# A change to a kernel

A Trainium2 kernel in raw Bass. Each change is traced through the code before it is run; then its result is given, and at the end why.

## The inputs

The reference program's inputs, by name, type and shape:

~~~text
x: float32 [4, 256, 128]
ctx_768: float32 [4, 512, 96]
L0_xattn_Wq: float32 [128, 512]
L0_xattn_Wk: float32 [96, 512]
L0_xattn_Wv: float32 [96, 512]
L0_xattn_Wo: float32 [512, 128]
L0_xattn_bo: float32 [128]
L0_ffn_w1: float32 [128, 512]
L0_ffn_b1: float32 [512]
L0_ffn_w2: float32 [512, 128]
L0_ffn_b2: float32 [128]
L1_xattn_Wq: float32 [128, 128]
L1_xattn_bq: float32 [128]
L1_xattn_Wk: float32 [96, 128]
L1_xattn_bk: float32 [128]
L1_xattn_Wv: float32 [96, 128]
L1_xattn_bv: float32 [128]
L1_xattn_W1: float32 [128, 256]
L1_xattn_b1: float32 [256]
L1_xattn_W2: float32 [256, 128]
L1_xattn_b2: float32 [128]
L1_ffn_Wg: float32 [128, 8]
L1_ffn_W1: float32 [8, 128, 512]
L1_ffn_W2: float32 [8, 512, 128]
L1_ffn_W3: float32 [8, 128, 512]
~~~

## The kernel

This version passes the check below. Parts that the changes do not touch are left out, as marked.

~~~python
from contextlib import ExitStack
import concourse.bass as bass
from concourse import mybir
ALU = mybir.AluOpType
ACT = mybir.ActivationFunctionType
F32 = mybir.dt.float32
F16 = mybir.dt.float16
AX_X = mybir.AxisListType.X
P = 128
B = 4
S = 256
T = 2
C = 512
CD = 96
KT = C // P
H0, DH0 = 8, 64
H1, DH1 = 16, 8
M0 = H0 * DH0 // P
FF = 4
E = 8
MAGIC = 12582912.0
FIX = 256.0
STEP = 64
BREAK = STEP * MAGIC
EPS = 1e-5
SEL0 = 64
SEL1 = 96
VW = DH1 + 1
PLACES = {
    0: {"max": (1.5, 1.0), "sum": 1.38, "av": (-0.38, 0.96), "f_ln": -0.65, "f_xn": 0.92, "f_xT": 1.2,
        "up0": (1.4, 0.13), "round": 1.57, "floor": 2.0, "nodes": 2.17, "slope": 3.0, "interp": 3.5, "ident": 3.7,
        "down0": 4.26, "q1_ln": 4.45, "q1_xn": 4.74, "q1_xT": 5.3, "q1": 6.29, "k1": 2.03, "bounce": 5.87,
        "sT": 4.02, "oT": (5.14, 0.74), "aT": (5.76, 0.9), "y0": (6.08, 1.12), "v0": (3.6, 1.0),
        "k0": (2.01, 0.41), "q0_ln": -0.27, "q0_xn": 1.32, "q0_xT": 1.04, "q0": (1.92, 0.5), "v1": 5.11,
        "zeros": 3.67, "init": (1.0, 2.0), "rows": 0.84},
    1: {"max": (2.4, 1.01), "av": (0.3, 1.0), "f_ln": 0.18, "f_xn": 1.29, "f_xT": 1.39, "up0": (1.87, 0.4),
        "round": 2.76, "floor": 2.8, "nodes": 3.39, "slope": 4.4, "interp": 5.2, "ident": 5.69, "down0": 5.86,
        "q1_ln": 8.4, "q1_xn": 9.17, "q1_xT": 10.0, "q1": 11, "k1": 9.53, "bounce": 11.61, "sT": 4.1,
        "oT": (4.64, 2.0), "aT": (6.0, 2.0), "y0": (7.3, 2.0), "oT1": (4.52, 0.7), "aT1": 6.54, "h1": 8.28,
        "y1": 9.07, "v1": 5.94, "stage": (0.62, 1.9), "split": (0.6, 1.9), "ex_ln": (11.14, 1.0),
        "ex_xn": (12.57, 1.0), "ex_xT": (12.68, 1.0), "logits": (14.14, 1.0), "route": 16.14, "rows": 2.43},
}
SHIFTED = {
    (0, 'init'): (0.81, 2.0), (0, 'k0'): (3.3, 0.6), (0, 'max'): (3.9, 0.65), (0, 'q0'): (6.4, 0.5),
    (0, 'q0_xT'): 5.8, (0, 'q0_xn'): 5.08, (0, 'rows'): 0.26, (0, 'v0'): (7.61, 0.7), (1, 'av'): (-0.19, 1.0),
    (1, 'k0'): (2.01, 0.61), (1, 'max'): (1.87, 1.0), (1, 'q0'): (1.33, 0.5), (2, 'down0'): 4.35,
    (2, 'f_ln'): 0.02, (2, 'interp'): 3.48, (2, 'q1'): 5.66, (2, 'slope'): 2.71, (2, 'sum'): 2.35,
    (2, 'v0'): (3.6, 1.02), (3, 'av'): (-0.45, 0.96), (3, 'nodes'): 2.58, (3, 'oT'): (5.14, 0.71), (3, 'sT'): 3.68,
    (3, 'v1'): 5.23, (4, 'av'): (0.05, 1.0), (4, 'bounce'): 12.04, (4, 'down0'): 7.55, (4, 'f_ln'): 1.46,
    (4, 'f_xT'): 2.5, (4, 'f_xn'): 2.1, (4, 'floor'): 3.9, (4, 'ident'): 6.9, (4, 'interp'): 6.3,
    (4, 'nodes'): 4.19, (4, 'oT'): (5.0, 1.99), (4, 'round'): 3.55, (4, 'rows'): 2.08, (4, 'slope'): 5.5,
    (4, 'up0'): (2.97, 0.4), (5, 'down0'): 6.46, (5, 'f_xT'): 1.72, (5, 'oT1'): (4.69, 0.7),
    (5, 'split'): (-0.81, 1.9), (5, 'stage'): (0.5, 2.08), (5, 'y1'): 8.94, (6, 'aT1'): 6.21, (6, 'h1'): 7.87,
    (6, 'max'): (2.62, 1.01), (6, 'oT1'): (4.19, 0.7), (6, 'y1'): 8.74, (7, 'ex_ln'): (11.42, 1.0)}
def schedule():
    placed = []
    def put(it, place, *step):
        heads = H0 if it < B else H1
        if place >= heads:
            it, place = it + 1, place - heads
        placed.append((it, place, len(placed), step))
    first = [("init", 0), ("warm", 10), ("ln", "q0", 0), ("split_w", 0), ("cT", 0), ("warm", 6), ("xn", "q0", 0), ("k0", 0, 0), ("warm", 4), ("xT", "q0", 0), ("k0", 0, 1), ("k0", 0, 2), ("k0", 0, 3),
             ("q0", 0, 0), ("q0", 0, 1), ("stack0", 0), ("split_w", 1), ("cT", 1), ("ln", "q0", 1), ("v0", 0, 0), ("v0", 0, 1), ("xn", "q0", 1), ("init", 1),
             ("v0", 0, 2), ("v0", 0, 3), ("cT", 2), ("cT", 3), ("xT", "q0", 1),
             ("max", 0, 0, 0), ("k0", 1, 0), ("max", 0, 0, 1), ("k0", 1, 1), ("max", 0, 0, 2), ("k0", 1, 2), ("max", 0, 0, 3), ("rows", 0, 0, 0)]
    for what in first:
        put(-1, 0, *what)
    for n, h in enumerate(range(4, H0)):
        put(0, 0.5 + 0.6 * n, "max", 0, 0, h)
    put(0, 3.1, "rows", 0, 0, 1)
    put(0, 0.1, "k0", 1, 3)
    for i in range(2):
        put(0, 0.7 + 0.6 * i, "q0", 1, i)
    for it in range(2 * B):
        layer, b = it // B, it % B
        heads = H0 if layer == 0 else H1
        at = PLACES[layer]
        def step(name, *what, n=0):
            place = SHIFTED.get((it, name), at[name])
            put(it, place if not isinstance(place, tuple) else place[0] + n * place[1], *what)
        nxt = (layer, b + 1) if b + 1 < B else (1, 0) if layer == 0 else None
        if nxt:
            put(it, 1.7 if it == 0 else -0.01, "stack0" if nxt[0] == 0 else "stack1", nxt[1])
            for h in range(H0 if nxt[0] == 0 else H1):
                n = h if (nxt[0] == layer) else h / 2
                step("max", "max", *nxt, h, n=n)
                if h % 4 == 3:
                    first_max, distance = SHIFTED.get((it, "max"), at["max"])
                    put(it, first_max + n * distance + SHIFTED.get((it, "rows"), at["rows"]), "rows", *nxt, h // 4)
        for h in range(heads):
            put(it, h, "sc", layer, b, h)
            if layer == 0:
                put(it, h + SHIFTED.get((it, "sum"), at["sum"]), "sum", b, h)
        for g in range(heads // 4):
            first_chunk, distance = SHIFTED.get((it, "av"), at["av"])
            for c in range(4):
                put(it, 4 * g + 4 + first_chunk + c * distance, "av", layer, b, g, c)
        if 1 <= it <= B:
            step("sT", "sT", it - 1)
# ... lines 100 to 153 left out
        for chunk, kind in ((11, "ln"), (13, "xn"), (15, "xT")):
# ... lines 155 to 172 left out
def project1(put, b):
    for i in range(T):
        put("oT1", i, "oT1", b, i)
    put("aT1", 0, "aT1", b)
    put("h1", 0, "h1", b)
    put("y1", 0, "y1", b)
def tokens(put, b, n):
    put("ex_ln", n, "ln", "ex", b)
    put("ex_xn", n, "xn", "ex", b)
    put("ex_xT", n, "xT", "ex", b)
    put("logits", n, "logits", b)
def build(nc, t, out):
    ctx = ExitStack()
    with ctx:
        def sb(name, shape, dt=F32):
            return ctx.enter_context(nc.sbuf_tensor(name, shape, dt))
        def sem(name):
            return ctx.enter_context(nc.semaphore(name))
        def sems(name, n):
            return [sem(f"{name}{i}") for i in range(n)]
        ident = sb("ident", [P, P])
        x_sb = sb("x_sb", [P, B * T, P])
        cT = sb("cT", [CD, 2, B * C], F16)
        wc = sb("wc", [CD, 2, 2 * H0 * DH0 + 2 * P], F16)
        wq0 = sb("wq0", [P, H0 * DH0])
# ... lines 198 to 212 left out
        f1b2 = sb("f1b2", [P, P])
        region = sb("region", [P, 24576], F16)
        kA = region[:, 0:8192].rearrange("p (b h k) -> p b h k", b=2, h=H0)
        kB = region[:, 8192:16384].rearrange("p (b h k) -> p b h k", b=2, h=H0)
        qA = region[:, 16384:20480].rearrange("p (b h k) -> p b h k", b=2, h=H0)
        qB = region[:, 20480:24576].rearrange("p (b h k) -> p b h k", b=2, h=H0)
        ew = [region[:, 8192 * i:8192 * (i + 1)].rearrange("p (s e n) -> p s e n", s=2, e=E) for i in range(3)]
        kS = sb("kS", [P, 2, H1, C], F16)
        qS = sb("qS", [P, 2, H1, S], F16)
        kx = sb("kx", [P, 2, M0, C], F16)
        qx = sb("qx", [P, 2, M0, S], F16)
        v0 = sb("v0", [P, 2, KT, H0 * DH0])
        VR = VW * H1 + 32 - VW
        v1 = v0[:, 0, :, :].rearrange("p k n -> p (k n)")[:, 0:2 * KT * VR].rearrange("p (b k n) -> p b k n", b=2, k=KT)
        stage = v0[:, 1, 0:2, :]
        probs = sb("probs", [P, 8, KT * S])
        raw = probs[:, 0:2, :].rearrange("p a b -> p (a b)")[:, 0:B * KT * CD].rearrange("p (c d) -> p c d", d=CD)
        wc_in = probs[0:CD, 2:4, :].rearrange("p a b -> p (a b)")[:, 0:2 * H0 * DH0 + 2 * P]
        xn = sb("xn", [P, 2, T, P])
        xT = sb("xT", [P, 2, S])
        xh = qS[:, 0, 0:8, :].rearrange("p h n -> p (h n)").rearrange("p (s n) -> p s n", s=2)
        cmp_ = kS[:, 0, 0:4, :].rearrange("p h n -> p (h n)").bitcast(F32).rearrange("p (s t e f) -> p s t e f", s=2, t=B * T, e=E)
        mx = sb("mx", [P, 2, T, H1])
        stats = sb("stats", [P, T, 6])
        meanvar = sb("meanvar", [P, 2, T, 2])
        veps = sb("veps", [P, 2, T])
        rstd = sb("rstd", [P, 2, T])
        mhalf = sb("mhalf", [P, T])
        euler = sb("euler", [P, 1])
        ones = sb("ones", [P, 32])
        node_bias = sb("node_bias", [P, 2])
        osb = sb("osb", [P, 4, S])
        ssb = sb("ssb", [P, 2, S])
        rden = sb("rden", [P, T, H1])
        a0 = sb("a0", [P, M0 * P])
        aT = sb("aT", [P, M0 * P])
        ytmp = sb("ytmp", [P, T, P])
        lg = kS[:, 0, 4:6, :].rearrange("p h n -> p (h n)").bitcast(F32).rearrange("p (i t e) -> p i t e", i=8, t=B * T)
        gs = sb("gs", [P, 4, B * T])
        tri = sb("tri", [P, E, E])
        comb = sb("comb", [P, B * T, E])
        fixed = [v.rearrange("p (i n) -> p i n", n=FF * S) for v in (
            kS[:, 1, :, :].rearrange("p h n -> p (h n)").bitcast(F32), region[:, 16384:24576].bitcast(F32))]
        warm_in = qx[:, 0, 0:2, :].rearrange("p m n -> p (m n)")
        psums = sb("psums", [P, 4, S])
        mrow = sb("mrow", [4, S], F16)
        sg = probs[:, 0, :].rearrange("p (a b) -> p a b", a=2)
        hp = probs[:, 1, :].rearrange("p (a b) -> p a b", a=2)
        hh = probs[:, 2:6, :].bitcast(F16).rearrange("p (b s) (f n) -> p b s f n", b=2, f=FF)
        p_sc = ctx.enter_context(nc.psum_tensor("p_sc", [P, 2, 512], F32))
        p_o = ctx.enter_context(nc.psum_tensor("p_o", [P, 2, 512], F32))
        p_misc = ctx.enter_context(nc.psum_tensor("p_misc", [P, 4, 512], F32))
        dk = nc.dram_tensor("k_scratch", (B, P, 2, C), F16).ap()
        dq = nc.dram_tensor("q_scratch", (B, P, 2, S), F16).ap()
        ld_x, ld_c = sems("ld_x", 2), sems("ld_c", 2)
# ... lines 268 to 275 left out
        misc_free = sems("misc_free", 4)
        ln_var, ln_rstd, ln_xn = sem("ln_var"), sem("ln_rstd"), sem("ln_xn")
        k_hi, q_hi = sem("k_hi"), sem("q_hi")
        k_stacked, q_stacked = sem("k_stacked"), sem("q_stacked")
# ... lines 280 to 290 left out
        order = schedule()
        norms = [tuple(at) for kind, *at in order if kind == "ln"]
        misc = {}
        ring = {"short": False, 0: 0, 1: 0, 2: 0, 3: 0}
        def misc_take(pe, key):
            bank = len(misc) % 4 if not ring["short"] else 2 + len(misc) % 2
            ring[bank] += 1
            use = ring[bank]
            if use > 1:
                pe.wait_ge(misc_free[bank], use - 1)
            misc[key] = (bank, use)
            return p_misc[:, bank, :], misc_full[bank]
        def misc_wait(eng, key):
            bank, use = misc[key]
            eng.wait_ge(misc_full[bank], use)
            return p_misc[:, bank, :], misc_free[bank]
        def misc_done(eng, key):
            bank, use = misc[key]
            eng.wait_ge(misc_free[bank], use)
        block = ctx.enter_context(nc.Block())
        def head_number(layer, b, h):
            return b * H0 + h if layer == 0 else B * H0 + b * H1 + h
        def group_number(layer, b, g):
            return b * 2 + g if layer == 0 else B * 2 + b * 4 + g
        @block.tensor
        def _(pe):
            def transposes(key, parts):
                ps, full = misc_take(pe, key)
                at = 0
                for src in parts:
                    k, m = src.shape
                    last = pe.transpose(ps[0:m, at:at + k], src, ident[0:k, 0:k])
                    at += k
                last.then_inc(full, 1)
            def context(b):
                if b < 2:
                    pe.wait_ge(ld_c[b], 16)
                if b == 0:
                    pe.wait_ge(const_pe, 1)
                transposes(("cT", b), [raw[:, b * KT + i, :] for i in range(KT)])
            def warm(n):
                pe.wait_ge(warm_set, 1)
                for _ in range(n):
                    pe.matmul(p_o[:, 1, :], warm_in[:, 0:P], warm_in, start=True, stop=True)
            def keys0(b, m):
                if b == 0 and m == 0:
                    pe.wait_ge(wc_split, 1)
                if m == 0:
                    misc_done(pe, ("cT", b))
                ps, full = misc_take(pe, ("k0", b, m))
                for i, (ws, cs) in enumerate(((0, 0), (1, 0), (0, 1))):
                    last = pe.matmul(ps, wc[:, ws, m * P:(m + 1) * P], cT[:, cs, b * C:(b + 1) * C], start=(i == 0), stop=(i == 2))
                last.then_inc(full, 1)
            def values0(b, kt):
                if b == 0 and kt == 0:
                    pe.wait_ge(wc_split, 2)
                ps, full = misc_take(pe, ("v0", b, kt))
                for i, (cs, ws) in enumerate(((0, 0), (0, 1), (1, 0))):
                    last = pe.matmul(ps, cT[:, cs, b * C + kt * P:b * C + (kt + 1) * P], wc[:, ws, H0 * DH0:2 * H0 * DH0],
                                     start=(i == 0), stop=(i == 2))
                last.then_inc(full, 1)
            def xt(kind, b):
                n = norms.index((kind, b))
                pe.wait_ge(ln_xn, n + 1)
                transposes(("xT", kind, b), [xn[:, n % 2, i, :] for i in range(T)])
            def queries0(b, i):
                n = norms.index(("q0", b))
                if b == 0 and i == 0:
                    pe.wait_ge(ld_w0, 16)
                misc_done(pe, ("xT", "q0", b))
                ps, full = misc_take(pe, ("q0", b, i))
                for m in (2 * i, 2 * i + 1):
                    last = pe.matmul(ps[:, (m % 2) * S:(m % 2 + 1) * S], wq0[:, m * P:(m + 1) * P], xT[:, n % 2, :],
                                     start=True, stop=True)
                last.then_inc(full, 1)
            def maxima(layer, b, h):
                u = head_number(layer, b, h)
                if h == 0:
# ... lines 369 to 375 left out
                for i in range(T):
                    ps, full = misc_take(pe, ("max", layer, b, h, i))
                    pe.matmul(ps, q[:, i * P:(i + 1) * P], k, start=True, stop=True).then_inc(full, 1)
            def rows(layer, b, g):
                last = {misc["max", layer, b, h, i][0]: ("max", layer, b, h, i) for h in range(4 * g, 4 * g + 4) for i in range(T)}
                for key in last.values():
                    misc_done(pe, key)
                transposes(("rows", layer, b, g), [mx[:, b % 2, i, 4 * g:4 * g + 4] for i in range(T)])
# ... lines 384 to 402 left out
            def attend(layer, b, g, c):
# ... lines 404 to 425 left out
                else:
# ... lines 427 to 431 left out
                    if c == 3:
                        last.then_inc(av_done, 1)
            def sums_t(b):
                pe.wait_ge(o_free, 2 * (b + 1))
                transposes(("sT", b), [ssb[:, g, i * P:(i + 1) * P] for i in range(T) for g in range(2)])
            def heads_t(b, i):
                transposes(("oT", b, i), [osb[:, m, i * P:(i + 1) * P] for m in range(M0)])
            def heads_back(b, i):
                misc_done(pe, ("oT", b, i))
                transposes(("aT", b, i), [a0[:, m * P:(m + 1) * P] for m in range(M0)])
            def project0(b, i):
                if b == 0 and i == 0:
                    pe.wait_ge(ld_w1, 16 * 6)
                misc_done(pe, ("aT", b, i))
                ps, full = misc_take(pe, ("y0", b, i))
                for m in range(M0):
                    last = pe.matmul(ps[:, 0:P], aT[:, m * P:(m + 1) * P], wo0[:, m, :], start=(m == 0), stop=(m == M0 - 1))
                last.then_inc(full, 1)
            def up0(b, i):
                n = norms.index(("f", b))
                misc_done(pe, ("xT", "f", b))
                ps, full = misc_take(pe, ("h0", b, i))
                for f in (2 * i, 2 * i + 1):
                    last = pe.matmul(ps[:, (f % 2) * S:(f % 2 + 1) * S], f0w1[:, f * P:(f + 1) * P], xT[:, n % 2, :],
                                     start=True, stop=True)
                last.then_inc(full, 1)
            def down0(b):
                pe.wait_ge(hidden, b + 1)
                ps, full = misc_take(pe, ("z0", b))
                hid = fixed[b // 2][:, 0, :]
                for i in range(T):
                    for f in range(FF):
                        last = pe.matmul(ps[:, i * P:(i + 1) * P], hid[:, f * S + i * P:f * S + (i + 1) * P], f0w2[:, f, :],
                                         start=(f == 0), stop=(f == FF - 1))
                last.then_inc(full, 1)
            def keys1(b):
                if b == 0:
                    pe.wait_ge(ld_w2, 16 * 9)
                ps, full = misc_take(pe, ("k1", b))
                at = 2 * H0 * DH0
                for i, (ws, cs) in enumerate(((0, 0), (1, 0), (0, 1))):
                    last = pe.matmul(ps, wc[:, ws, at:at + P], cT[:, cs, b * C:(b + 1) * C], start=(i == 0), stop=(i == 2))
                last.then_inc(full, 1)
            def values1(b):
                ps, full = misc_take(pe, ("v1", b))
                at = 2 * H0 * DH0 + P
                for kt in range(KT):
                    for i, (cs, ws) in enumerate(((0, 0), (0, 1), (1, 0))):
                        last = pe.matmul(ps[:, kt * P:(kt + 1) * P], cT[:, cs, b * C + kt * P:b * C + (kt + 1) * P], wc[:, ws, at:at + P],
                                         start=(i == 0), stop=(i == 2))
                last.then_inc(full, 1)
            def queries1(b):
                n = norms.index(("q1", b))
                misc_done(pe, ("xT", "q1", b))
                ps, full = misc_take(pe, ("q1", b))
                pe.matmul(ps[:, 0:S], wq1[:, :], xT[:, n % 2, :], start=True, stop=True).then_inc(full, 1)
            def heads_t1(b, i):
                if i == 0:
                    pe.wait_ge(o_free, 2 * B + 4 * (b + 1))
                transposes(("oT1", b, i), [osb[:, g, i * P:(i + 1) * P] for g in range(4)])
            def heads_back1(b):
                misc_done(pe, ("oT1", b, 0))
                misc_done(pe, ("oT1", b, 1))
                transposes(("aT1", b), [a0[:, i * P:(i + 1) * P] for i in range(T)])
            def up1(b):
                misc_done(pe, ("aT1", b))
                ps, full = misc_take(pe, ("h1", b))
                for f in range(2):
                    last = pe.matmul(ps[:, f * S:(f + 1) * S], f1w1[:, f * P:(f + 1) * P], aT[:, 0:S], start=True, stop=True)
                last.then_inc(full, 1)
            def down1(b):
                misc_done(pe, ("h1", b))
                ps, full = misc_take(pe, ("y1", b))
                for i in range(T):
                    for f in range(2):
                        last = pe.matmul(ps[:, i * P:(i + 1) * P], ssb[:, f, i * P:(i + 1) * P], f1w2[:, f, :],
                                         start=(f == 0), stop=(f == 1))
                last.then_inc(full, 1)
            def logits(b):
                n = norms.index(("ex", b))
                misc_done(pe, ("xT", "ex", b))
                ps, full = misc_take(pe, ("logits", b))
                for i in range(T):
                    last = pe.matmul(ps[:, i * E:(i + 1) * E], xT[:, n % 2, i * P:(i + 1) * P], wg[:, :], start=True, stop=True)
                last.then_inc(full, 1)
# ... lines 517 to 554 left out
            def down_last(f):
# ... lines 556 to 564 left out
                if f == FF - 1:
                    last.then_inc(y_full, 1)
            steps = {"dn_last": down_last, "warm": warm, "cT": context, "k0": keys0, "v0": values0, "xT": xt, "q0": queries0, "max": maxima, "rows": rows, "sc": scores,
                     "av": attend, "sT": sums_t, "oT": heads_t, "aT": heads_back, "y0": project0, "up0": up0, "down0": down0,
                     "k1": keys1, "v1": values1, "q1": queries1, "oT1": heads_t1, "aT1": heads_back1, "h1": up1, "y1": down1,
                     "logits": logits, "gu": gate_up, "dn": down}
            for kind, *at in order:
                if kind in steps:
                    steps[kind](*at)
        @block.vector
        def _(dve):
            chain = [0]
            def link(ins):
                chain[0] += 1
                ins.then_inc(dve_chain, 1)
                dve.wait_ge(dve_chain, chain[0])
            def norm(kind, b):
                n = norms.index((kind, b))
                if n < 2:
                    dve.wait_ge(ld_x[n], 16)
                for i in range(T):
                    last = dve.bn_stats(stats[:, i, :], x_sb[:, b * T + i, :])
                link(last)
                for i in range(T):
                    last = dve.bn_aggr(meanvar[:, n % 2, i, :], stats[:, i, :])
                last.then_inc(ln_var, 1)
                dve.wait_ge(ln_var, n + 1)
            def normed(kind, b):
                n = norms.index((kind, b))
                dve.wait_ge(ln_rstd, n + 1)
                if n >= 2:
                    misc_done(dve, ("xT", *norms[n - 2]))
                for i in range(T):
                    last = dve.tensor_scalar(xn[:, n % 2, i, :], x_sb[:, b * T + i, :], meanvar[:, n % 2, i, 0:1],
                                             rstd[:, n % 2, i:i + 1], ALU.subtract, ALU.mult)
                last.then_inc(ln_xn, 1)
            def xt(kind, b):
                if kind == "ex":
                    dve.wait_ge(xh_hi, b + 1)
                    ps, free = misc_wait(dve, ("xT", kind, b))
                    dve.tensor_tensor(xh[:, 1, b * S:(b + 1) * S], ps[:, 0:S], xh[:, 0, b * S:(b + 1) * S], ALU.subtract).then_inc(free, 1)
            def split_w(n):
                cols = slice(0, H0 * DH0) if n == 0 else slice(H0 * DH0, None)
                dve.wait_ge(wc_hi, n + 1)
                dve.tensor_tensor(wc[:, 1, cols], wc_in[:, cols], wc[:, 0, cols], ALU.subtract).then_inc(wc_split, 1)
            def context(b):
                dve.wait_ge(c_hi, b + 1)
                ps, free = misc_wait(dve, ("cT", b))
                cols = slice(b * C, (b + 1) * C)
                dve.tensor_tensor(cT[:, 1, cols], ps[0:CD, :], cT[:, 0, cols], ALU.subtract).then_inc(free, 1)
            def keys0(b, m):
                dve.wait_ge(k_hi, b * M0 + m + 1)
                ps, free = misc_wait(dve, ("k0", b, m))
                dve.tensor_tensor(kx[:, 1, m, :], ps, kx[:, 0, m, :], ALU.subtract).then_inc(free, 1)
            def queries0(b, i):
                dve.wait_ge(q_hi, b * 2 + i + 1)
                ps, free = misc_wait(dve, ("q0", b, i))
                dve.tensor_tensor(qx[:, 1, 2 * i:2 * i + 2, :].rearrange("p m n -> p (m n)"), ps,
                                  qx[:, 0, 2 * i:2 * i + 2, :].rearrange("p m n -> p (m n)"), ALU.subtract).then_inc(free, 1)
            def maxima(layer, b, h):
                for i in range(T):
                    ps, free = misc_wait(dve, ("max", layer, b, h, i))
                    dve.tensor_reduce(mx[:, b % 2, i, h:h + 1], ps, AX_X, ALU.max).then_inc(free, 1)
            def init(n):
                if n < 2:
                    dve.memset(kB[SEL0:P, n, :, :].rearrange("p h k -> p (h k)").bitcast(F32), 0.0).then_inc(zero_kb, 1)
                    dve.memset(qB[SEL0:P, n, :, :].rearrange("p h k -> p (h k)").bitcast(F32), 0.0).then_inc(zero_kb, 1)
                    dve.wait_ge(zero_kb, 2 * n + 2)
            def rows(layer, b, g):
                heads = slice(4 * g, 4 * g + 4)
                dst = qB[SEL0:SEL0 + 4, b % 2, heads, :] if layer == 0 else qS[SEL1:SEL1 + 4, b % 2, heads, :]
                misc_done(dve, ("rows", layer, b, g))
                dve.tensor_copy(dst, mrow[:, :].unsqueeze(1).broadcast_to([4, 4, S])).then_inc(rows_set, 1)
                dve.wait_ge(rows_set, group_number(layer, b, g) + 1)
            def sums_t(b):
                ps, free = misc_wait(dve, ("sT", b))
                dve.reciprocal(rden[:, :, 0:H0], ps.rearrange("p (i h r) -> p i h r", i=T, r=32)[:, :, :, 0]).then_inc(free, 1)
                misc_done(dve, ("sT", b))
            def heads_t(b, i):
                ps, free = misc_wait(dve, ("oT", b, i))
                dve.tensor_tensor(a0[:, :].rearrange("p (h d) -> p h d", h=H0), ps.rearrange("p (h d) -> p h d", h=H0),
                                  rden[:, i, 0:H0].unsqueeze(2).broadcast_to([P, H0, DH0]), ALU.mult).then_inc(free, 1)
            def add_to_x(b, key, bias, tiles=slice(0, T)):
                ps, free = misc_wait(dve, key)
                n = tiles.stop - tiles.start
                tokens, biased = x_sb[:, b * T:(b + 1) * T, :][:, tiles, :], ytmp[:, tiles, :]
                dve.tensor_tensor(biased, ps[:, 0:n * P].rearrange("p (a b) -> p a b", a=n),
                                  bias.unsqueeze(1).broadcast_to([P, n, P]), ALU.add).then_inc(free, 1)
                misc_done(dve, key)
                link(dve.tensor_tensor(tokens, tokens, biased, ALU.add))
            def project0(b, i):
                if b == 0 and i == 0:
                    dve.wait_ge(ld_w1, 16 * 6)
                    dve.tensor_scalar(f0b1x[:, :], f0b1[:, :], FIX, None, ALU.mult).then_inc(f0b1_set, 1)
                add_to_x(b, ("y0", b, i), bo0[:, :], slice(i, i + 1))
            def rounded(b):
                N, F, G, Y1 = (fixed[b // 2][:, i, :] for i in range(4))
                for i in range(2):
                    misc_done(dve, ("h0", b, i))
                link(dve.tensor_scalar(N, N, MAGIC, MAGIC, ALU.add, ALU.subtract))
                link(dve.tensor_scalar(Y1, N, -4 * FIX, 4 * FIX - 1, ALU.max, ALU.min))
            def floor(b):
                N, F, G, Y1 = (fixed[b // 2][:, i, :] for i in range(4))
                link(dve.tensor_scalar(G, Y1, -(STEP - 1) / 2, BREAK, ALU.add, ALU.add))
                dve.scalar_tensor_tensor(F, G, BREAK, Y1, ALU.subtract, ALU.subtract).then_inc(breaks, 1)
                dve.wait_ge(breaks, b + 1)
            def slope(b):
                N, F, G, Y1 = (fixed[b // 2][:, i, :] for i in range(4))
                dve.wait_ge(nodes, 2 * (b + 1))
                link(dve.tensor_tensor(Y1, Y1, G, ALU.subtract))
                link(dve.scalar_tensor_tensor(F, F, -FIX / STEP, Y1, ALU.mult, ALU.mult))
            def interp(b):
                N, F, G, Y1 = (fixed[b // 2][:, i, :] for i in range(4))
                link(dve.scalar_tensor_tensor(G, G, FIX, F, ALU.mult, ALU.add))
            def identity(b):
                N, F, G, Y1 = (fixed[b // 2][:, i, :] for i in range(4))
                link(dve.tensor_scalar(G, G, MAGIC, MAGIC + 4 * FIX - 1, ALU.add, ALU.subtract))
                dve.scalar_tensor_tensor(N, N, 4 * FIX - 1, G, ALU.max, ALU.add).then_inc(hidden, 1)
                dve.wait_ge(hidden, b + 1)
            def add0(b):
                ps, free = misc_wait(dve, ("z0", b))
                flat = ytmp[:, :, :].rearrange("p a b -> p (a b)")
                dve.scalar_tensor_tensor(ytmp[:, :, :], ps[:, 0:T * P].rearrange("p (a b) -> p a b", a=T), 1.0 / FIX,
                                         f0b2[:, :].unsqueeze(1).broadcast_to([P, T, P]), ALU.mult, ALU.add).then_inc(free, 1)
                misc_done(dve, ("z0", b))
                link(dve.tensor_scalar(flat, flat, FIX, MAGIC, ALU.mult, ALU.add))
                link(dve.tensor_scalar(flat, flat, MAGIC, 1.0 / FIX, ALU.subtract, ALU.mult))
                link(dve.tensor_tensor(x_sb[:, b * T:(b + 1) * T, :], x_sb[:, b * T:(b + 1) * T, :], ytmp[:, :, :], ALU.add))
            def keys1(b):
                dve.wait_ge(k_hi, B * M0 + b + 1)
                ps, free = misc_wait(dve, ("k1", b))
                dve.scalar_tensor_tensor(kx[:, 1, 0, :], ps, bk1[:, 0:1], kx[:, 0, 0, :], ALU.add, ALU.subtract).then_inc(free, 1)
            def values1(b):
                ps, free = misc_wait(dve, ("v1", b))
                if b == 0:
                    dve.wait_ge(stack_init, 6)
                for kt in range(KT):
                    last = dve.tensor_tensor(v1[:, b % 2, kt, 0:VW * H1].rearrange("p (h c) -> p h c", c=VW)[:, :, 0:DH1],
                                             ps[:, kt * P:(kt + 1) * P].rearrange("p (h d) -> p h d", h=H1),
                                             bv1[:, :].rearrange("p (h d) -> p h d", h=H1), ALU.add)
                last.then_inc(free, 1)
            def queries1(b):
                dve.wait_ge(q_hi, 2 * B + b + 1)
                ps, free = misc_wait(dve, ("q1", b))
                dve.scalar_tensor_tensor(qx[:, 1, 0, :], ps[:, 0:S], bq1[:, 0:1], qx[:, 0, 0, :], ALU.add, ALU.subtract).then_inc(free, 1)
            def heads_t1(b, i):
                ps, free = misc_wait(dve, ("oT1", b, i))
                cols = ps.rearrange("p (h r) -> p h r", r=32)
                link(dve.reciprocal(rden[:, i, :], cols[:, :, DH1]))
                dve.tensor_tensor(a0[:, i * P:(i + 1) * P].rearrange("p (h d) -> p h d", h=H1), cols[:, :, 0:DH1],
                                  rden[:, i, :].unsqueeze(2).broadcast_to([P, H1, DH1]), ALU.mult).then_inc(free, 1)
            def add1(b):
                add_to_x(b, ("y1", b), f1b2[:, :])
            def logits(b):
                ps, free = misc_wait(dve, ("logits", b))
                dve.tensor_copy(lg[:, 0, b * T:(b + 1) * T, :], ps[:, 0:T * E].rearrange("p (t e) -> p t e", t=T)).then_inc(free, 1)
                misc_done(dve, ("logits", b))
            def route(half):
                NT = B * T // 2
                r = slice(half * NT, half * NT + NT)
                logit, dif = (lg[:, i, r, :] for i in range(2))
                top = gs[:, 0, r]
                def wide(v):
                    return v.unsqueeze(2).broadcast_to([P, NT, E])
                link(dve.tensor_reduce(top, logit, AX_X, ALU.max))
                dve.tensor_tensor(dif, logit, wide(top), ALU.subtract).then_inc(gate_dif, 1)
            def shares(half):
                NT = B * T // 2
                r = slice(half * NT, half * NT + NT)
                ex, prob = (lg[:, i, r, :] for i in (2, 3))
                norm_, inv = (gs[:, i, r] for i in (1, 2))
                dve.wait_ge(gate_exp, half + 1)
                link(dve.tensor_reduce(norm_, ex, AX_X, ALU.add))
                link(dve.reciprocal(inv, norm_))
                link(dve.tensor_tensor(prob, ex, inv.unsqueeze(2).broadcast_to([P, NT, E]), ALU.mult))
            def compare(half):
                NT = B * T // 2
                prob = lg[:, 3, half * NT:(half + 1) * NT, :]
                for i in range(NT):
                    this = prob[:, i, :].unsqueeze(2).broadcast_to([P, E, E])
                    other = prob[:, i, :].unsqueeze(1).broadcast_to([P, E, E])
                    dve.tensor_tensor(cmp_[:, 0, half * NT + i, :, :], other, this, ALU.is_gt)
                    last = dve.tensor_tensor(cmp_[:, 1, half * NT + i, :, :], other, this, ALU.is_equal)
                link(last)
            def rank(half):
                NT = B * T // 2
                r = slice(half * NT, half * NT + NT)
                picked = lg[:, 4, r, :]
                great, same = (cmp_[:, i, r, :, :].rearrange("p t e f -> p t (e f)") for i in range(2))
                link(dve.tensor_tensor(same, same, tri[:, :, :].rearrange("p e f -> p (e f)").unsqueeze(1).broadcast_to([P, NT, E * E]), ALU.mult))
                link(dve.tensor_tensor(great, great, same, ALU.add))
                link(dve.tensor_reduce(picked, cmp_[:, 0, r, :, :], AX_X, ALU.add))
            def best(half):
                NT = B * T // 2
                r = slice(half * NT, half * NT + NT)
                prob, picked = (lg[:, i, r, :] for i in (3, 4))
                top, norm_, inv = (gs[:, i, r] for i in range(3))
                link(dve.scalar_tensor_tensor(picked, picked, 1.5, prob, ALU.is_lt, ALU.mult))
                link(dve.tensor_reduce(top, picked, AX_X, ALU.add))
                link(dve.tensor_scalar(norm_, top, 1e-8, None, ALU.add))
                link(dve.reciprocal(inv, norm_))
                link(dve.tensor_tensor(comb[:, r, :], picked, inv.unsqueeze(2).broadcast_to([P, NT, E]), ALU.mult))
            def product(k):
                dve.wait_ge(sg_done, k + 1)
                if k >= 2:
                    dve.wait_ge(hl_done, k - 1)
                dve.tensor_tensor(hp[:, k % 2, :], sg[:, k % 2, :], p_sc[:, k % 2, :], ALU.mult).then_inc(hp_done, 1)
            def low(k):
                n, f = k // FF, k % FF
                dve.wait_ge(hh_done, k + 1)
                dve.tensor_tensor(hh[:, n % 2, 1, f, :], hp[:, k % 2, :], hh[:, n % 2, 0, f, :], ALU.subtract).then_inc(hl_done, 1)
            def mix(n):
                half, e = n // E, n % E
                dve.wait_ge(y_full, n + 1)
                if n:
                    dve.wait_ge(y_free, n)
                for i in range(4):
                    tt = half * 4 + i
                    last = dve.scalar_tensor_tensor(x_sb[:, tt, :], p_o[:, n % 2, i * P:(i + 1) * P], comb[:, tt, e:e + 1],
                                                    x_sb[:, tt, :], ALU.mult, ALU.add)
                last.then_inc(y_free, 1)
            def activate(n, f):
                k = n * FF + f
                if n < 2 * E:
                    product(k)
                if k:
                    low(k - 1)
                if f == 3 and n:
                    mix(n - 1)
            dve.memset(warm_in.bitcast(F32), 0.0).then_inc(warm_set, 1)
            steps = {"split_w": split_w, "cT": context, "ln": norm, "xn": normed, "xT": xt, "k0": keys0, "q0": queries0, "init": init, "max": maxima, "rows": rows, "sT": sums_t, "oT": heads_t,
                     "y0": project0, "round": rounded, "floor": floor, "slope": slope, "interp": interp, "ident": identity, "down0": add0,
                     "k1": keys1, "v1": values1, "q1": queries1, "oT1": heads_t1, "y1": add1, "logits": logits, "route": route, "shares": shares, "compare": compare, "rank": rank,
                     "best": best, "act": activate, "mix": mix}
            for kind, *at in order:
                if kind in steps:
                    steps[kind](*at)
        @block.scalar
        def _(act):
            def copy_out(dst, key, src=lambda ps: ps):
                ps, free = misc_wait(act, key)
                act.copy(dst, src(ps)).then_inc(free, 1)
            def split_w(n):
                cols = slice(0, H0 * DH0) if n == 0 else slice(H0 * DH0, None)
                act.wait_ge(*((ld_wk0, 16) if n == 0 else (ld_wc, 48)))
                act.copy(wc[:, 0, cols], wc_in[:, cols]).then_inc(wc_hi, 1)
            def context(b):
                ps, _free = misc_wait(act, ("cT", b))
                act.copy(cT[:, 0, b * C:(b + 1) * C], ps[0:CD, :]).then_inc(c_hi, 1)
            def keys0(b, m):
                if b and m == 0:
                    act.wait_ge(k_stacked, 96 * b)
                ps, _free = misc_wait(act, ("k0", b, m))
                act.copy(kx[:, 0, m, :], ps).then_inc(k_hi, 1)
            def values0(b, kt):
                copy_out(v0[:, b % 2, kt, :], ("v0", b, kt))
            def xt(kind, b):
                n = norms.index((kind, b))
                if kind != "ex":
                    copy_out(xT[:, n % 2, :], ("xT", kind, b), lambda ps: ps[:, 0:S])
                else:
                    ps, _free = misc_wait(act, ("xT", kind, b))
                    act.copy(xT[:, n % 2, :], ps[:, 0:S])
                    act.copy(xh[:, 0, b * S:(b + 1) * S], ps[:, 0:S]).then_inc(xh_hi, 1)
            def queries0(b, i):
                if b and i == 0:
                    act.wait_ge(q_stacked, 96 * b)
                ps, _free = misc_wait(act, ("q0", b, i))
                act.copy(qx[:, 0, 2 * i:2 * i + 2, :].rearrange("p m n -> p (m n)"), ps).then_inc(q_hi, 1)
            def rows(layer, b, g):
                n = group_number(layer, b, g)
                if n:
                    act.wait_ge(rows_set, n)
                copy_out(mrow[:, :], ("rows", layer, b, g), lambda ps: ps[0:4, 0:S])
            def softmax(layer, b, h):
                u = head_number(layer, b, h)
                n = group_number(layer, b, h // 4)
                if u == 2:
                    act.wait_ge(wc_split, 2)
                for half in range(2):
                    act.wait_ge(sc_full[half], u + 1)
                    if half == 0 and n > 1:
                        act.wait_ge(av_done, n - 1)
                    act.activation(probs[:, h % 8, half * 512:(half + 1) * 512], p_sc[:, half, :], ACT.Exp,
                                   scale=(DH0 if layer == 0 else DH1) ** -0.5).then_inc(sc_free[half], 1)
            def outputs(layer, b, g, c):
                if c < 3:
                    return
# ... lines 853 to 859 left out
            def heads_back(b, i):
                copy_out(aT[:, :], ("aT", b, i))
            def up0(b, i):
                if b == 0 and i == 0:
                    act.wait_ge(f0b1_set, 1)
                ps, free = misc_wait(act, ("h0", b, i))
                for f in (2 * i, 2 * i + 1):
                    last = act.activation(fixed[b // 2][:, 0, f * S:(f + 1) * S], ps[:, (f % 2) * S:(f % 2 + 1) * S], ACT.Identity,
                                          bias=f0b1x[:, f:f + 1], scale=FIX)
                last.then_inc(free, 1)
            def nodes_at(b):
                G, Y1 = (fixed[b // 2][:, i, :] for i in (2, 3))
                act.wait_ge(breaks, b + 1)
                act.activation(Y1, G, ACT.Gelu, bias=node_bias[:, 1:2], scale=1 / FIX).then_inc(nodes, 1)
                act.wait_ge(nodes, 2 * b + 1)
                act.activation(G, G, ACT.Gelu, bias=node_bias[:, 0:1], scale=1 / FIX).then_inc(nodes, 1)
            def keys1(b):
                if b == 0:
                    act.wait_ge(k_stacked, 96 * B)
                else:
                    act.wait_ge(k_bounced, 16 * b)
                ps, _free = misc_wait(act, ("k1", b))
                act.activation(kx[:, 0, 0, :], ps, ACT.Identity, bias=bk1[:, 0:1]).then_inc(k_hi, 1)
            def queries1(b):
                if b == 0:
                    act.wait_ge(q_stacked, 96 * B)
                else:
                    act.wait_ge(q_bounced, 16 * b)
                ps, _free = misc_wait(act, ("q1", b))
                act.activation(qx[:, 0, 0, :], ps[:, 0:S], ACT.Identity, bias=bq1[:, 0:1]).then_inc(q_hi, 1)
            def heads_back1(b):
                copy_out(aT[:, 0:S], ("aT1", b), lambda ps: ps[:, 0:S])
            def up1(b):
                ps, free = misc_wait(act, ("h1", b))
                act.activation(ssb[:, 0, :], ps[:, 0:S], ACT.Relu, bias=f1b1[:, 0:1])
                act.activation(ssb[:, 1, :], ps[:, S:2 * S], ACT.Relu, bias=f1b1[:, 1:2]).then_inc(free, 1)
            def activate(n, f):
                k = n * FF + f
                if n < 2 * E:
                    if k == 0:
                        act.wait_ge(av_done, 6 * B)
                    act.wait_ge(gu_full, k + 1)
                    act.activation(sg[:, k % 2, :], p_misc[:, k % 2, :], ACT.Silu).then_inc(sg_done, 1)
                if k:
                    last_n, last_f = (k - 1) // FF, (k - 1) % FF
                    act.wait_ge(hp_done, k)
                    if last_n >= 2 and last_f == 0:
                        act.wait_ge(y_full, last_n - 1)
                    act.copy(hh[:, last_n % 2, 0, last_f, :], hp[:, (k - 1) % 2, :]).then_inc(hh_done, 1)
            steps = {"split_w": split_w, "cT": context, "k0": keys0, "v0": values0, "xT": xt, "q0": queries0, "rows": rows, "sc": softmax, "av": outputs,
                     "aT": heads_back, "up0": up0, "nodes": nodes_at, "k1": keys1, "q1": queries1, "aT1": heads_back1, "h1": up1,
                     "act": activate}
            for kind, *at in order:
                if kind in steps:
                    steps[kind](*at)
        @block.gpsimd
        def _(pool):
            chain = [0]
            def link(ins):
                chain[0] += 1
                ins.then_inc(pool_chain, 1)
                pool.wait_ge(pool_chain, chain[0])
            def norm(kind, b):
                n = norms.index((kind, b))
                pool.wait_ge(ln_var, n + 1)
                link(pool.tensor_scalar(veps[:, n % 2, :], meanvar[:, n % 2, :, 1], EPS, None, ALU.add))
                pool.tensor_tensor(rstd[:, n % 2, :], veps[:, n % 2, :], mhalf[:, :], ALU.pow).then_inc(ln_rstd, 1)
                pool.wait_ge(ln_rstd, n + 1)
            def select(heads):
                link(pool.affine_select(out=heads, in_=heads, compare_op=ALU.not_equal, fill=-1.0, base=0,
                                        pattern=[[-1, 4], [0, C]], channel_multiplier=1))
            def init(n):
                if n < 2:
                    pool.wait_ge(zero_kb, 2 * n + 1)
                    for g in range(H0 // 4):
                        select(kB[SEL0:P, n, 4 * g:4 * g + 4, :])
                elif n < 4:
                    link(pool.memset(qS[:, n - 2, :, :].rearrange("p h k -> p (h k)").bitcast(F32), 0.0))
                elif n == 4:
                    link(pool.memset(tri[:, :, :], 1.0))
                    link(pool.affine_select(out=tri[:, :, :], in_=tri[:, :, :], compare_op=ALU.is_gt, fill=0.0, base=0,
                                            pattern=[[1, E], [-1, E]], channel_multiplier=0))
                    link(pool.memset(kS[:, 0, :, :].rearrange("p h k -> p (h k)").bitcast(F32), 0.0))
                    for g in range(H1 // 4):
                        select(kS[SEL1:P, 0, 4 * g:4 * g + 4, :])
                else:
                    pool.wait_ge(av_done, 2 * (B - 1))
                    link(pool.memset(v1, 0.0))
                    for b in range(2):
                        link(pool.memset(v1[:, b, :, 0:VW * H1].rearrange("p k (h c) -> p k h c", c=VW)[:, :, :, DH1], 1.0))
                pool.sem_inc(stack_init, 1)
            def sums(b, h):
                u = head_number(0, b, h)
                n = group_number(0, b, h // 4)
# ... lines 954 to 962 left out
            def route(half):
                r = slice(half * B * T // 2, (half + 1) * B * T // 2)
                pool.wait_ge(gate_dif, half + 1)
                pool.tensor_tensor(lg[:, 2, r, :], euler[:, :].unsqueeze(2).broadcast_to([P, B * T // 2, E]), lg[:, 1, r, :],
                                   ALU.pow).then_inc(gate_exp, 1)
                pool.wait_ge(gate_exp, half + 1)
            def split(c):
                w, e = (c % 2, c // 2) if c < 2 * E else (2, c - 2 * E)
                pool.wait_ge(ld_stage[c % 2], 16 * (c // 2 + 1))
                link(pool.tensor_copy(ew[w][:, 0, e, :], stage[:, c % 2, :]))
                pool.tensor_tensor(ew[w][:, 1, e, :], stage[:, c % 2, :], ew[w][:, 0, e, :], ALU.subtract).then_inc(stage_free, 1)
                pool.wait_ge(stage_free, c + 1)
            link(pool.memset(ident[:, :], 0.0))
            link(pool.affine_select(out=ident[:, :], in_=ident[:, :], compare_op=ALU.not_equal, fill=1.0, base=0,
                                    pattern=[[-1, P]], channel_multiplier=1))
            pool.sem_inc(const_pe, 1)
            link(pool.memset(mhalf[:, :], -0.5))
            link(pool.memset(node_bias[:, 0:1], -BREAK / FIX))
            link(pool.memset(node_bias[:, 1:2], (STEP - BREAK) / FIX))
            link(pool.memset(ones[:, :], 1.0))
            link(pool.memset(euler[:, :], 2.718281828459045))
            pool.sem_inc(const_pe, 1)
            steps = {"ln": norm, "sum": sums, "init": init, "route": route, "split": split}
            for kind, *at in order:
                if kind in steps:
                    steps[kind](*at)
        @block.sync
        def _(sp):
            def row(v):
                return v.rearrange("(a d) -> a d", a=1).partition_broadcast(P)
# ... lines 993 to 995 left out
            sp.dma_start(wc_in[:, 0:H0 * DH0], t["L0_xattn_Wk"]).then_inc(ld_wk0, 16)
            sp.dma_start(x_sb[:, 0:T, :], x_in[:, 0, :, :]).then_inc(ld_x[0], 16)
            sp.dma_start(wq0[:, :], t["L0_xattn_Wq"]).then_inc(ld_w0, 16)
            sp.dma_start(wc_in[:, H0 * DH0:2 * H0 * DH0], t["L0_xattn_Wv"]).then_inc(ld_wc, 16)
# ... lines 1000 to 1002 left out
            sp.dma_start(raw[:, KT:, :], t["ctx_768"][1:B].rearrange("b (k p) d -> p (b k) d", p=P)).then_inc(ld_c[1], 16)
            sp.dma_start(x_sb[:, T:, :], t["x"][1:B].rearrange("b (i p) d -> p (b i) d", p=P)).then_inc(ld_x[1], 16)
            def stack0(b):
                for src, what, landed, a, bb in ((kx, "k0", k_stacked, kA, kB), (qx, "q0", q_stacked, qA, qB)):
# ... lines 1007 to 1010 left out
                    for i in range(2):
                        rows = slice(64 * i, 64 * i + 64)
                        low = 0 if what == "k0" else 1
                        sp.dma_start(a[0:64, b % 2, i::2, :], src[rows, 0, :, :]).then_inc(landed, 16)
                        sp.dma_start(a[64:128, b % 2, i::2, :], src[rows, low, :, :]).then_inc(landed, 16)
                        sp.dma_start(bb[0:64, b % 2, i::2, :], src[rows, 1 - low, :, :]).then_inc(landed, 16)
            def bounce(b):
                for src, key, bounced, scr in ((kx, "k1", k_bounced, dk), (qx, "q1", q_bounced, dq)):
                    misc_done(sp, (key, b))
                    sp.dma_start(scr[b], src[:, :, 0, :]).then_inc(bounced, 16)
# ... lines 1021 to 1031 left out
            def zeros():
                misc_done(sp, ("z0", 1))
                sp.wait_ge(stack_init, 5)
                sp.dma_start(kS[3 * DH1:P, 1, :, :], kS[3 * DH1:P, 0, :, :]).then_inc(stack_copied, 16)
# ... lines 1036 to 1067 left out
            for half in range(2):
                sp.wait_ge(y_free, E * (half + 1))
                sp.dma_start(out.rearrange("b (i p) d -> p (b i) d", p=P)[:, half * 4:half * 4 + 4, :],
                             x_sb[:, half * 4:half * 4 + 4, :]).then_inc(stored, 16)
            sp.wait_ge(stored, 32)
_INS = ['x', 'ctx_768', 'L0_xattn_Wq', 'L0_xattn_Wk', 'L0_xattn_Wv', 'L0_xattn_Wo', 'L0_xattn_bo', 'L0_ffn_w1', 'L0_ffn_b1',
        'L0_ffn_w2', 'L0_ffn_b2', 'L1_xattn_Wq', 'L1_xattn_bq', 'L1_xattn_Wk', 'L1_xattn_bk', 'L1_xattn_Wv', 'L1_xattn_bv',
        'L1_xattn_W1', 'L1_xattn_b1', 'L1_xattn_W2', 'L1_xattn_b2', 'L1_ffn_Wg', 'L1_ffn_W1', 'L1_ffn_W2', 'L1_ffn_W3']
def kernel(**inputs):
# ... lines 1077 to 1082 left out
    for name in _INS:
# ... lines 1084 to 1088 left out
        aps[name] = nc.dram_tensor(f"in_{name}_dram", a.shape, _mybir.dt.from_np(a.dtype), kind="ExternalInput").ap()
    out = nc.dram_tensor("out_dram", (B, S, P), _mybir.dt.float32, kind="ExternalOutput").ap()
# ... lines 1091 to 1094 left out
~~~

## The check

Each version is built for the chip and then run in the instruction-level simulator with its race detector on. The run must end, and the outputs must be finite and agree with the reference within bounds. A version can fail by a data race, a semaphore race, a deadlock, NaN or inf, wrong values, a read of memory that it has not written, or a refusal by the build. The simulator fills memory that was never written with NaN and refuses most reads of bytes that still belong to an earlier tile.

## Change 1, to the kernel above

~~~diff
--- before.py
+++ after.py
@@ -237,6 +237,7 @@
         meanvar = sb("meanvar", [P, 2, T, 2])
         veps = sb("veps", [P, 2, T])
         rstd = sb("rstd", [P, 2, T])
+        shift = sb("shift", [P, 2, T])
         mhalf = sb("mhalf", [P, T])
         euler = sb("euler", [P, 1])
         ones = sb("ones", [P, 32])
@@ -589,15 +590,6 @@
                     last = dve.bn_aggr(meanvar[:, n % 2, i, :], stats[:, i, :])
                 last.then_inc(ln_var, 1)
                 dve.wait_ge(ln_var, n + 1)
-            def normed(kind, b):
-                n = norms.index((kind, b))
-                dve.wait_ge(ln_rstd, n + 1)
-                if n >= 2:
-                    misc_done(dve, ("xT", *norms[n - 2]))
-                for i in range(T):
-                    last = dve.tensor_scalar(xn[:, n % 2, i, :], x_sb[:, b * T + i, :], meanvar[:, n % 2, i, 0:1],
-                                             rstd[:, n % 2, i:i + 1], ALU.subtract, ALU.mult)
-                last.then_inc(ln_xn, 1)
             def xt(kind, b):
                 if kind == "ex":
                     dve.wait_ge(xh_hi, b + 1)
@@ -792,7 +784,7 @@
                 if f == 3 and n:
                     mix(n - 1)
             dve.memset(warm_in.bitcast(F32), 0.0).then_inc(warm_set, 1)
-            steps = {"split_w": split_w, "cT": context, "ln": norm, "xn": normed, "xT": xt, "k0": keys0, "q0": queries0, "init": init, "max": maxima, "rows": rows, "sT": sums_t, "oT": heads_t,
+            steps = {"split_w": split_w, "cT": context, "ln": norm, "xT": xt, "k0": keys0, "q0": queries0, "init": init, "max": maxima, "rows": rows, "sT": sums_t, "oT": heads_t,
                      "y0": project0, "round": rounded, "floor": floor, "slope": slope, "interp": interp, "ident": identity, "down0": add0,
                      "k1": keys1, "v1": values1, "q1": queries1, "oT1": heads_t1, "y1": add1, "logits": logits, "route": route, "shares": shares, "compare": compare, "rank": rank,
                      "best": best, "act": activate, "mix": mix}
@@ -808,6 +800,15 @@
                 cols = slice(0, H0 * DH0) if n == 0 else slice(H0 * DH0, None)
                 act.wait_ge(*((ld_wk0, 16) if n == 0 else (ld_wc, 48)))
                 act.copy(wc[:, 0, cols], wc_in[:, cols]).then_inc(wc_hi, 1)
+            def normed(kind, b):
+                n = norms.index((kind, b))
+                act.wait_ge(ln_rstd, n + 1)
+                if n >= 2:
+                    misc_done(act, ("xT", *norms[n - 2]))
+                for i in range(T):
+                    last = act.activation(xn[:, n % 2, i, :], x_sb[:, b * T + i, :], ACT.Identity, bias=shift[:, n % 2, i:i + 1],
+                                          scale=rstd[:, n % 2, i:i + 1])
+                last.then_inc(ln_xn, 1)
             def context(b):
                 ps, _free = misc_wait(act, ("cT", b))
                 act.copy(cT[:, 0, b * C:(b + 1) * C], ps[0:CD, :]).then_inc(c_hi, 1)
@@ -906,7 +907,7 @@
                     if last_n >= 2 and last_f == 0:
                         act.wait_ge(y_full, last_n - 1)
                     act.copy(hh[:, last_n % 2, 0, last_f, :], hp[:, (k - 1) % 2, :]).then_inc(hh_done, 1)
-            steps = {"split_w": split_w, "cT": context, "k0": keys0, "v0": values0, "xT": xt, "q0": queries0, "rows": rows, "sc": softmax, "av": outputs,
+            steps = {"split_w": split_w, "cT": context, "xn": normed, "k0": keys0, "v0": values0, "xT": xt, "q0": queries0, "rows": rows, "sc": softmax, "av": outputs,
                      "aT": heads_back, "up0": up0, "nodes": nodes_at, "k1": keys1, "q1": queries1, "aT1": heads_back1, "h1": up1,
                      "act": activate}
             for kind, *at in order:
@@ -922,8 +923,10 @@
             def norm(kind, b):
                 n = norms.index((kind, b))
                 pool.wait_ge(ln_var, n + 1)
+                pool.tensor_scalar(shift[:, n % 2, :], meanvar[:, n % 2, :, 0], -1.0, None, ALU.mult)
                 link(pool.tensor_scalar(veps[:, n % 2, :], meanvar[:, n % 2, :, 1], EPS, None, ALU.add))
-                pool.tensor_tensor(rstd[:, n % 2, :], veps[:, n % 2, :], mhalf[:, :], ALU.pow).then_inc(ln_rstd, 1)
+                link(pool.tensor_tensor(rstd[:, n % 2, :], veps[:, n % 2, :], mhalf[:, :], ALU.pow))
+                pool.tensor_tensor(shift[:, n % 2, :], shift[:, n % 2, :], rstd[:, n % 2, :], ALU.mult).then_inc(ln_rstd, 1)
                 pool.wait_ge(ln_rstd, n + 1)
             def select(heads):
                 link(pool.affine_select(out=heads, in_=heads, compare_op=ALU.not_equal, fill=-1.0, base=0,
~~~

### Trace

1. The diff in its order.
- `shift = sb("shift", [P, 2, T])`: a new SBUF buffer, 16 bytes per partition.
- `normed` leaves the vector block, with its waits on `ln_rstd` and `misc_done("xT", norms[n - 2])`. Its entry in that block's `steps` goes too.
- `normed` appears in the scalar block: it reads `x_sb`, `shift` and `rstd`, writes `xn`, and increments `ln_xn`.
- The scalar `steps` gains `"xn": normed`.
- Pool `norm` gains a negated mean into `shift`, a link after the power, and a multiply that now carries `ln_rstd`.

2. Space. The printed buffers total about 201476 bytes per partition. The left-out weight and bias buffers, sized from their uses, add about 10320, which gives 211796. With `shift` the total is 211812 of about 212,800, so less than 1 KiB stays free. The left-out part is inferred from use, but 16 bytes do not decide it.

3. Operands. The scalar engine computes func(scale * in + bias), and the Trainium skill (ScalarE: Activation LUTs) allows `[128,1]` pointers for scale and bias. `shift[:, n % 2, i:i + 1]` and `rstd[:, n % 2, i:i + 1]` are `[P, 1]` fp32. All pool operands lie in SBUF. The result is rstd*x - mean*rstd, algebraically the old (x - mean)*rstd. For n=0, T=2 gives two activations, one per tile.

4. Who writes `shift` first? Pool `norm` for n=0 waits `ln_var >= 1`, writes shift[0] = -mean, then veps under a link. The power runs under a second link, and the multiply increments `ln_rstd` to 1. Only then does the scalar engine pass `act.wait_ge(ln_rstd, 1)`. Both pointers are written by then.

5. Is the first pool instruction finished when the multiply reads it? It carries no increment. Two links lie between: the veps instruction is issued later and its completion is waited on. The skill's GPSIMD page warns about reads of partitions that a different core wrote, while each core takes its own 16 partitions in sequence. Here every operand stays on its own partition, and a core reaches veps only after its share of the negation. All cores must finish veps before the chain passes. The multiply also reads `rstd`, closed by the link on the power. In-place `shift` is the same elements.

6. Does `x_sb` reach the scalar engine ordered? For n=0 vector waits `ld_x[0] >= 16`, then bn_stats is linked, bn_aggr raises `ln_var`, pool raises `ln_rstd`, and scalar waits on it. For later norms the writes of `add_to_x` and `add0` sit under `link`, whose wait precedes bn_stats on the same queue.

7. Can vector overwrite `x_sb` while scalar still reads it? For "q0" the next writer is y0, which waits on a matmul behind xT on PE, and PE's `xt` waits `ln_xn >= n + 1`. For "f" the path is ln_xn, xT, h0, hidden, z0, add0. For "q1" it ends in y1, and for "ex" in logits and then mix. The second activation carries the increment, and the skill makes this queue strict FIFO. Each path passes through `ln_xn`.

8. The removed vector wait on `ln_rstd`: what now keeps `norm(n+2)` from overwriting `meanvar[n % 2]` while pool reads, and pool from overwriting `rstd`/`shift` while scalar reads? A vector wait on a PE result issued after xT of norm n, before that ln, is enough.
- n=2 over n=0: in `first`, PE does xT q0 1 before max 0,0,0, and vector `maxima` waits on that full count. This implies `ln_xn >= 2`, so both first norms are read.
- n=3 (q0 at iteration 1) over n=1: closed by the same wait.
- Middle: an f norm and a q1 norm appear to alternate. xT at 1.2 or 5.3 precedes the next same-parity ln by most of an iteration, with max, h0 or q1 waits between.
- End, iteration 7: ex_ln at 11.42, 12.42 and ex_xT from 12.68. Before the third ex ln vector runs `xt("ex", ...)` of the first, waiting `xh_hi` and the transpose.
The exact puts for these lines are left out in `schedule`; the printed places show no gap.

9. `xn[n % 2]`: PE must have read norm n-2's data. `act.misc_done(("xT", *norms[n - 2]))` closes it. Its free count comes from scalar's own earlier copy, or from vector for "ex", already in the order. The keys exist because the PE block fills `misc` first.

10. Deadlock on the scalar queue? An inversion exists: q0_xT is 1.04 and q0_xn 1.32 in iteration 1, so PE stops at 1.04 until scalar reaches 1.32. Does scalar need a PE step placed between? At first sight f_xT at 1.2 does, a scalar copy behind PE's stopped queue.

11. Correction to that suspicion: f of batch 0 needs y0 of batch 0. That runs with the sT/oT/aT group in iteration 1 at 6.08 and 7.2, so f starts in iteration 2 (`(2, 'f_ln'): 0.02`). In iteration 1, scalar has sc at 1.0, v0 chunks spilled from iteration 0 at 0.31, 1.01 and 1.71, and rows near 0.71. The q0 steps are at 1.33 and 1.83. None falls between 1.04 and 1.32. The v0 chunk at 1.01 is before the stopped PE step. No cycle is seen, narrowly.

12. Startup: scalar's first xn follows cT 0. It needs vector ln and pool ln, where pool's `init(0)` waits `zero_kb >= 1` from vector's `init(0)`, the first step. Nothing there needs a later scalar step. At the tail, ln at 11, xn at 13 and xT at 15 keep their order; their surrounding lines are left out.

13. Semaphores: `ln_xn` now has one incrementing engine, scalar, and `ln_rstd` still only pool, once per norm. Neither count changes.

14. Weighing. The riskiest new access is scalar's read of `shift`/`rstd` against pool's overwrite two norms later. It is closed through PE's `pe.wait_ge(ln_xn, n + 1)` and the following vector waits on misc_full. The second risk is the 1.04/1.32 inversion, where no scalar step falls between. Slight rounding changes remain, well within what the algebra preserves. The forecast is that the version passes.

Verdict before the run: it passes the check (chance of passing: 77 in 100).

### Result

The version deadlocked.

~~~text
DeadlockException: Deadlock detected!
simulate(): machine quiescent with 9 timeline(s) still parked — deadlock:
  Core 0: ACT waits for PE, PE waits for ACT.
  Core 0: ACT is stuck at I-5407 (TensorCopy, kernel.py:798): misc_full0 (Sem120) is 17 and must be >= 18. PE I-449 (Matmult, kernel.py:323) would add 1, but comes 2 instructions after I-447, where PE is stuck; 68 more instructions would add to it.
  Core 0: PE is stuck at I-447 (EventSemaphore, just before kernel.py:323): ln_xn (Sem130) is 3 and must be >= 4. ACT I-5411 (Activation, kernel.py:809) would add 1, but comes 3 instructions after I-5407, where ACT is stuck; 12 more instructions would add to it.
  Core 0: PL is stuck at I-6604 (TensorTensor, kernel.py:962): av_done (Sem143) is 1 and must be >= 2. PE I-495 (Matmult, kernel.py:424) would add 1, but comes 38 instructions after I-447, where PE is stuck; 22 more instructions would add to it.
  Core 0: DVE is stuck at I-4002 (EventSemaphore, just before kernel.py:614): q_hi (Sem132) is 6 and must be >= 7. ACT I-5414 (TensorCopy, kernel.py:834) would add 1, but comes 5 instructions after I-5407, where ACT is stuck; 5 more instructions would add to it.
  Core 0: SP is stuck at I-7114 (EventSemaphore, just before kernel.py:1017): misc_free2 (Sem126) is 17 and must be >= 19. ACT I-5416 (TensorCopy, kernel.py:798) would add 1, but come
~~~

## Trying a fix

ACT is stuck in `copy_out` waiting for `misc_full0` (17, needs 18); the PE Matmult I-449 that adds it follows PE's wait at I-447 for `ln_xn` >= 4. That is the fourth norm, "q0" of batch 3, in iteration 1. ACT's own increment, I-5411 in `normed`, comes after I-5407. The stuck copy is therefore ACT's `xt` at `q0_xT` 1.04, and the normalization it needs stands later in the same queue, at `q0_xn` 1.32. Steps 10 and 11 looked only for steps strictly between the two places and missed the copy at 1.04 itself. The change's `"xn": normed` in the scalar `steps` set it off: the vector block had no such copy for "q0". A repair must place xn after ln (-0.27) and before xT. The other printed ln/xn/xT places already ascend. Moving xn leaves PE's order and `misc_take` numbering alone. The message's last line is cut.

~~~diff
--- before.py
+++ after.py
@@ -32,5 +32,5 @@
         "down0": 4.26, "q1_ln": 4.45, "q1_xn": 4.74, "q1_xT": 5.3, "q1": 6.29, "k1": 2.03, "bounce": 5.87,
         "sT": 4.02, "oT": (5.14, 0.74), "aT": (5.76, 0.9), "y0": (6.08, 1.12), "v0": (3.6, 1.0),
-        "k0": (2.01, 0.41), "q0_ln": -0.27, "q0_xn": 1.32, "q0_xT": 1.04, "q0": (1.92, 0.5), "v1": 5.11,
+        "k0": (2.01, 0.41), "q0_ln": -0.27, "q0_xn": 0.92, "q0_xT": 1.04, "q0": (1.92, 0.5), "v1": 5.11,
         "zeros": 3.67, "init": (1.0, 2.0), "rows": 0.84},
     1: {"max": (2.4, 1.01), "av": (0.3, 1.0), "f_ln": 0.18, "f_xn": 1.29, "f_xT": 1.39, "up0": (1.87, 0.4),
~~~

With `q0_xn` at 0.92, ACT raises `ln_xn` to 4 before its copy at 1.04, and PE can fill bank 0. Vector and pool run this norm's ln at -0.27, so `ln_rstd` needs nothing from a later ACT step. No count, bank or space total changes; iteration 0 keeps its shifted 5.08. The remaining risk is a fault the deadlock hid: a race on `meanvar`, `shift` or `rstd` near left-out steps, or rounding. The printed waits appear to close these. Chance of passing: 86 in 100.

The patched version passed the check.

The run confirms the new order: with `q0_xn` at 0.92 the deadlock is gone and no hidden fault showed; the patched version was not run on a chip. The patch cures the fault and keeps the whole change. In iteration 1 the activations now precede ACT's `sc` at 1.0. That a repair "must place xn after ln" was too strict: the two stand in different queues, and `act.wait_ge(ln_rstd, n + 1)` orders them, provided that no vector or pool step up to that ln waits for an ACT step behind xn. That iteration 1 issues "q0" of batch 3 rests partly on left-out puts.

## Why change 1 failed

The deciding rule is that one engine's queue is in order, and a wait at its head cannot be met by its own later instruction. The Trainium skill (PSUM — Partial Sum Buffer) calls the ScalarE queue strict FIFO. Before the change `normed` ran on vector, so ACT's waiting copy could not hold it back. A chip would hang too (not run).

The trace in hindsight. Steps 10 and 11 went wrong. Step 10 noticed the inversion, "q0_xT is 1.04 and q0_xn 1.32 in iteration 1, so PE stops at 1.04 until scalar reaches 1.32", and asked only about steps between those places. Step 11 answered "None falls between 1.04 and 1.32".

The scalar half of the xT step itself was overlooked, although `"xT": xt` stands in the same scalar `steps` as `"xn": normed`. Step 10 even treated `f_xT` as a scalar copy without applying that to `q0_xT`.

"No cycle is seen, narrowly" is false, and step 14's "no scalar step falls between" is no safeguard. Step 2's 201476 for the printed buffers recounts; its 10320 for the left-out ones is inferred, as the step says, and the printed lines cannot confirm it. The places, the `SHIFTED` table and both step functions were printed and sufficed to raise the question for iteration 1.

To carry over. When a step moves to another engine's in-order queue, check at every scheduled place, overrides included, that it is issued before each step on that same queue whose wait depends on its result. Include the new engine's own half of a step shared with PE. The moved step's own waits must likewise depend on no later step of that queue.
